# A change to a kernel

A Trainium2 kernel in raw Bass. Each change is traced through the code before it is run; then its result is given, and at the end why.

## The inputs

From the reference program:

~~~python
kernel_name = 'mk_adj_preln_d4_adj_128_13c5c0'
~~~

The reference program's inputs, by name, type and shape:

~~~text
x: float32 [32, 512, 128]
adj: float32 [512, 512]
L0_gnn_others_weight: float32 [128, 128]
L0_gnn_self_weight: float32 [128, 128]
L0_gnn_att_weight: float32 [256, 1]
L1_gnn_Wp: float32 [128, 128]
L1_gnn_bp: float32 [128]
L1_gnn_a_src: float32 [128]
L1_gnn_a_dst: float32 [128]
L1_gnn_gat_g: float32 [128]
L1_gnn_gat_b: float32 [128]
L1_gnn_eps: float32 [1]
L1_gnn_W1: float32 [128, 128]
L1_gnn_b1: float32 [128]
L1_gnn_mlp_g: float32 [128]
L1_gnn_mlp_b: float32 [128]
L1_gnn_W2: float32 [128, 128]
L1_gnn_b2: float32 [128]
L2_gnn_W: float32 [128, 128]
L2_gnn_a: float32 [256, 1]
L2_gnn_bias: float32 [128]
L3_gnn_W: float32 [2, 128, 128]
L3_gnn_e: float32 [1, 256]
L3_gnn_bias: float32 [128]
~~~

## The kernel

This version passes the check below. Parts that the changes do not touch are left out, as marked.

~~~python
from contextlib import ExitStack
import concourse.bass as bass
from concourse import mybir
P = 128
ALU = mybir.AluOpType
ACT = mybir.ActivationFunctionType
F32 = mybir.dt.float32
F32R = mybir.dt.float32r
I32 = mybir.dt.int32
AX_X = mybir.AxisListType.X
NS = 6
G = 2
# ... lines 13 to 17 left out
STEPS = [
# ... lines 19 to 68 left out
    ("scale3", 0, "act"),
    ("norm3", 2, "pe act"),
    ("shift3", 0, "pool"),
    ("feat3", 4, "pe act dve"),
    ("agg3", 2, "pe dve"),
# ... lines 74 to 80 stand in the diff
    ("ecover", 4, "pe dve"),
    ("evalue", 4, "pe dve"),
    ("emask", 0, "dve"),
    ("esoft", 0, "act dve"),
    ("eturn", 4, "pe act dve"),
]
TURNS = {
    "pe": ("gggg0110101020g2120012413240303410101033114040511522553305120232123223032304143130550100001110404151"
           "4214515042454505252101321322624224226736676743472662373343234433643474684867688646786758757383757785"
           "84838848854595599599655a6a99a56a6a79799699669769657a56656a777787a78776b6ab8abb8aa67b78aab8b889798ba8"
           "bacb8cbb8c9b9dadadbc8c89dd9899ca9aaaca99ade9aecaccdeeccbcedbdcdeedb9dbdde9e9bebeebbcbecefbfffafbbcdf"
           "cfdaafffdffdfcfccceccdecddcfdfeddedffbdeeefefeffebeecffdcffbdcedfefef"),
    "act": ("g0110g2021g01244303011200341105501103015142021303221023021351033012001014114250542403105245402215314"
           "512243563222446372573644622372343473346443688668747668537537655638847748854788599755596aa9686a659798"
# ... lines 95 to 105 stand in the diff
}
HOMES = ("0123456701234567012347056123412341235641702356415670415067125304304356717204356072071241207431256074"
         "3612543612354072361546150723461341634613461507234615072346150723461613450726712345016273473273250164"
         "7324732432473501647235021364721364507213607452136260745264051372640513762517640325031725031371250303"
         "0643071625642565307615423073067306713540276540465270413040410310652743103146527652703140314652703146"
# ... lines 111 to 117 left out
def wide(ap):
    return ap.to_broadcast([ap.shape[0], P])
def repeat(ap, n):
    return ap.unsqueeze(1).to_broadcast([ap.shape[0], n, ap.shape[1]])
def gnn_kernel(nc, x, adj, Wo_d, Ws_d, att0_d, Wp_d, bp_d, asrc_d, adst_d, gatg_d, gatb_d, eps_d, W1_d, b1_d,
               mlpg_d, mlpb_d, W2_d, b2_d, Wq_d, att2_d, bias2_d, W3_d, e_d, bias3_d, out):
    B, N, F = x.shape
    T = N // P
    TG = T * G
    HALF = T // 2
    WD = F + 2
    GROUPS = B // G
    NE = e_d.shape[1]
    MB = NE // P
    assert F == P and G == 2 and T == 4 and B % G == 0 and TG * F == 1024
    ctx = ExitStack()
    with ctx:
        def sb(name, shape, dt=F32, stack=ctx):
            return stack.enter_context(nc.sbuf_tensor(name, shape, dt))
        def sem(name):
            return ctx.enter_context(nc.semaphore(name))
        ps = [ctx.enter_context(nc.psum_tensor(f"ps{i}", [P, 1024], F32)) for i in range(4)]
        ident = sb("ident", [P, P])
        ones = sb("ones", [P, P])
        minus_half = sb("minus_half", [P, TG])
        adj_top = sb("adj_top", [P, HALF, N], F32R)
        maskT = sb("maskT", [P, T, N], F32R)
# ... lines 145 to 147 left out
        gin_hi = sb("gin_hi", [P, T, N], F32R)
        gin_lo = sb("gin_lo", [P, T, P], F32R)
# ... lines 150 to 157 left out
        pick = sb("pick", [P, P], F32R)
        bias_p = sb("bias_p", [P, WD], F32R)
        bias_1 = sb("bias_1", [P, F], F32R)
        bias_2 = sb("bias_2", [P, F], F32R)
# ... lines 162 to 167 left out
        share8 = sb("share8", [P, TG])
        loaded = {n: sem("loaded_" + n) for n in ("weights", "vectors", "rest")}
        adj_loaded = sem("adj_loaded")
        POOL_SETUP = 14
        POOL_IDENT = 10
        made = {n: sem("made_" + n) for n in (
            "pool", "adjn", "maskT", "turn", "WT_ps", "WT", "rowtot", "bprep", "wvec", "gin_hi", "counts",
            "off", "off_b", "off_col", "rowtot_b", "rank")}
        edge = {n: sem("edge_" + n) for n in ("rows", "at", "masked", "exp", "soft", "hi", "done")}
        dve_order = sem("dve_order")
        act_order = sem("act_order")
        pool_order = sem("pool_order")
        order = {}
        for e, turns in TURNS.items():
            todo = [(name for name, _, engines in steps if e in engines.split()) for steps in [STEPS] * GROUPS + [PREP]]
# ... lines 183 to 215 left out
        area = [ps[i // 2][:, N * (i % 2):N * (i % 2) + N] for i in range(BANKS)]
# ... lines 217 to 224 left out
        Y, LOW, HE, LOWB, HT, HI, ST, US, CD, CF, CE, CS, MX, SM, DS, HS, SR = ([] for _ in range(17))
# ... lines 226 to 248 left out
        with ExitStack() as sc:
# ... lines 250 to 255 left out
            bpcol, epscol = (sb(n, [P, 1], F32, sc) for n in ("bpcol", "epscol"))
            brow = sb("brow", [P, 3, F], F32, sc)
            bhi = sb("bhi", [P, 3, F], F32R, sc)
# ... lines 259 to 262 left out
            epsd = sb("epsd", [P, P], F32, sc)
            diagg = sb("diagg", [P, T, P], F32, sc)
            small = sb("small", [P, 8], F32, sc)
            wv = sb("wv", [P, 8], F32, sc)
            chi = sb("chi", [P, 1], F32R, sc)
# ... lines 268 to 271 left out
        with ExitStack() as sc:
# ... lines 273 to 278 left out
            rank = sb("rank", [P, T, N], F32R, sc)
            row_of = sb("row_of", [P, MB, N], F32R, sc)
            row_ofT = sb("row_ofT", [P, T, NE], F32R, sc)
            at = sb("at", [P, MB, N], F32R, sc)
            e_at_hi = sb("e_at_hi", [P, MB, N], F32R, sc)
            e_at_lo = sb("e_at_lo", [P, MB, N], F32R, sc)
            rowtot_b = sb("rowtot_b", [P, N], F32, sc)
            off_b = sb("off_b", [P, N], F32, sc)
            cntrep = sb("cntrep", [P, T, P], F32R, sc)
            below = sb("below", [P, T, NE], F32, sc)
            e255 = sb("e255", [P, 1], F32, sc)
            e_col = sb("e_col", [P, MB], F32, sc)
            e_hi = sb("e_hi", [P, MB], F32R, sc)
            e_lo = sb("e_lo", [P, MB], F32R, sc)
            m_int = sb("m_int", [P, NE], I32, sc)
            mc_int = sb("mc_int", [P, MB], I32, sc)
            m_row = sb("m_row", [P, NE], F32, sc)
            m_col = sb("m_col", [P, MB], F32, sc)
            cnt_row = sb("cnt_row", [P, T], F32, sc)
            off_col = sb("off_col", [P, T], F32, sc)
            end_col = sb("end_col", [P, T], F32, sc)
# ... lines 300 to 312 left out
        S_SUM, S_DIF, S_Q, S_DD, S_VAR, S_MEAN, S_RSTD, S_INV, S_RS, S_A, S_B, S_Z, S_SHIFT = range(13)
# ... lines 314 to 329 left out
        VECTORS = [(brow[p0:p0 + 1, k, :], v.partition_broadcast(1)) for p0 in (0, 32)
                   for k, v in enumerate((bp_d, b1_d, b2_d))] + [
                   (epscol[:], eps_d.partition_broadcast(P)),
                   *[(e_col[:, m:m + 1], column(e_d[0, m * P:(m + 1) * P])) for m in range(MB)]]
# ... lines 334 to 337 left out
        def rstd_of(pool, link, s, inv):
            TT, TS = nc.gpsimd.tensor_tensor, nc.gpsimd.tensor_scalar
            sm, st = SM[s], ST[s]
            TT(sm[:, S_DIF, :], st[:, :, 1], st[:, :, 4], ALU.subtract)
            TT(sm[:, S_Q, :], st[:, :, 2], st[:, :, 5], ALU.add)
            link(TT(sm[:, S_SUM, :], st[:, :, 1], st[:, :, 4], ALU.add))
            TT(sm[:, S_DD, :], sm[:, S_DIF, :], sm[:, S_DIF, :], ALU.mult)
            TS(sm[:, S_Q, :], sm[:, S_Q, :], 4.0 / F, 0.0 if inv else 4.0 * LN_EPS, ALU.mult, ALU.add)
            link(TS(sm[:, S_MEAN, :], sm[:, S_SUM, :], -0.5, None, ALU.mult))
            link(TT(sm[:, S_VAR, :], sm[:, S_Q, :], sm[:, S_DD, :], ALU.add))
            if inv:
                link(TT(sm[:, S_VAR, :], sm[:, S_VAR, :], sm[:, S_INV, :], ALU.mult))
                link(TT(sm[:, S_VAR, :], sm[:, S_VAR, :], sm[:, S_INV, :], ALU.mult))
                link(TS(sm[:, S_VAR, :], sm[:, S_VAR, :], 4.0 * LN_EPS, None, ALU.add))
            link(TT(sm[:, S_RSTD, :], sm[:, S_VAR, :], minus_half[:], ALU.pow))
            if inv:
                link(TT(sm[:, S_RSTD, :], sm[:, S_RSTD, :], sm[:, S_INV, :], ALU.mult))
            link(TS(sm[:, S_RSTD, :], sm[:, S_RSTD, :], 2.0, None, ALU.mult))
            return TT(sm[:, S_SHIFT, :], sm[:, S_RSTD, :], sm[:, S_MEAN, :], ALU.mult)
        def scaled(dst, src, s, func):
            for n in range(TG):
                a = nc.scalar.activation(dst[:, n, 0:F], src[:, n, 0:F], func, scale=SM[s][:, S_RSTD, n:n + 1],
                                         bias=SM[s][:, S_SHIFT, n:n + 1])
            return a
        with nc.Block() as block:
            @block.sync
            def _(sp):
# ... lines 365 to 370 left out
                for dst, src in REST:
                    sp.dma_start(dst, src).then_inc(loaded["rest"], 16)
                for s in taken:
                    sp.sem_inc(s, 1)
                for s in sig["stored"]:
                    sp.sem_inc(s, 16)
                sp.wait_ge(loaded["rest"], 16 * len(REST))
            @block.gpsimd
            def _(pool):
                nc.gpsimd.memset(ident[:], 0.0).then_inc(made["pool"], 1)
                nc.gpsimd.memset(ones[:], 1.0).then_inc(made["pool"], 1)
# ... lines 382 to 384 left out
                for zeros in (pick, bias_p, bias_1, bias_2):
                    nc.gpsimd.memset(zeros[:].bitcast(F32), 0.0).then_inc(made["pool"], 1)
                pool.wait_ge(made["pool"], 9)
                nc.gpsimd.affine_select(out=ident[:], in_=ident[:], compare_op=ALU.not_equal, fill=1.0, base=0,
                                        pattern=[[-1, P]], channel_multiplier=1).then_inc(made["pool"], 1)
                nc.gpsimd.affine_select(out=upper[:], in_=work1[:], compare_op=ALU.is_ge, fill=0.0, base=0,
                                        pattern=[[-P, T], [1, N]], channel_multiplier=-1).then_inc(made["pool"], 1)
                nc.gpsimd.affine_select(out=strict[:], in_=work1[:], compare_op=ALU.is_gt, fill=0.0, base=0,
                                        pattern=[[-P, T], [1, N]], channel_multiplier=-1).then_inc(made["pool"], 1)
                nc.gpsimd.iota(m_int[:], [[1, NE]], base=0, channel_multiplier=0).then_inc(made["pool"], 1)
                nc.gpsimd.iota(mc_int[:], [[P, MB]], base=0, channel_multiplier=1).then_inc(made["pool"], 1)
                order = [0]
                def link(ins):
# ... lines 398 to 403 stand in the diff
            @block.tensor
            def _(pe):
                T_, MM = nc.tensor.transpose, nc.tensor.matmul
                pe.wait_ge(made["adjn"], 1)
                pe.wait_ge(made["pool"], POOL_IDENT)
                for j in range(T):
                    for i in range(T):
                        o = (j % 2) * N + i * P
                        mm = T_(ps[j // 2][:, o:o + P], adjn[:, i, j * P:(j + 1) * P].bitcast(F32), ident[:])
                    if j % 2 == 1:
                        mm.then_inc(made["turn"], 1)
                pe.wait_ge(loaded["weights"], 16 * len(WEIGHTS))
                for n, w in enumerate((Wo, feat1w, feat2w)):
                    mm = T_(ps[2][:, N + n * P:N + (n + 1) * P], w[:, 0:F], ident[:])
# ... lines 418 to 420 left out
                for k in range(T):
                    mm = MM(ps[3][:, N:2 * N], cntrep[:, k, :], strict[:, k, :], start=(k == 0), stop=(k == T - 1))
                mm.then_inc(made["off"], 1)
                pe.wait_ge(made["maskT"], 2)
                for j in range(T):
                    mm = MM(ps[3][:, 0:N], ones_r[:], maskT[:, j, :], start=(j == 0), stop=(j == T - 1))
                mm.then_inc(made["rowtot"], 1)
                pe.wait_ge(made["bprep"], 1)
                pe.wait_ge(made["WT"], 1)
                MM(ps[2][:, 384:386], WoT[:], att0[:], start=True, stop=True)
# ... lines 431 to 446 stand in the diff
                for dst, src in WEIGHTS:
                    act.dma_start(dst, src).then_inc(loaded["weights"], 16)
                for dst, src in VECTORS:
                    act.dma_start(dst, src).then_inc(loaded["vectors"], 16)
                for h in range(2):
                    act.wait_ge(made["turn"], h + 1)
                    for k in (2 * h, 2 * h + 1):
                        for c in range(2):
                            n = c * (N // 2)
                            o = (k % 2) * N + n
                            a = A(maskT[:, k, n:n + N // 2], ps[h][:, o:o + N // 2], ACT.Copy,
                                  accum_out=cnt_half[:, k, c:c + 1])
                    a.then_inc(made["maskT"], 1)
                act.wait_ge(made["WT_ps"], 1)
                for n, w in enumerate((WoT, WpT, WqT)):
                    a = A(w[:], ps[2][:, N + n * P:N + (n + 1) * P], ACT.Copy)
                a.then_inc(made["WT"], 1)
# ... lines 464 to 472 stand in the diff
            @block.vector
            def _(dve):
                V = nc.vector
                order = [0]
                def link(ins):
                    order[0] += 1
                    ins.then_inc(dve_order, 1)
                    dve.wait_ge(dve_order, order[0])
# ... lines 481 to 483 left out
                link(V.reduce_sum(cnt_row[:], adjn[:].bitcast(F32), AX_X))
                V.tensor_scalar(norow[:], cnt_row[:], 0.0, None, ALU.is_equal)
                dve.wait_ge(made["pool"], POOL_SETUP)
                for k in range(T):
                    a = V.tensor_scalar(cntrep[:, k, :], ones[:], cnt_row[:, k:k + 1], None, ALU.mult)
                a.then_inc(made["counts"], 1)
                dve.wait_ge(loaded["weights"], 16 * len(WEIGHTS))
                V.tensor_tensor(asum[:], asd[:, 0:1], asd[:, 1:2], ALU.add)
                V.tensor_scalar(bprep[:], ones[:], bpcol[:, 0:1], None, ALU.mult).then_inc(made["bprep"], 1)
                V.tensor_copy(adj_top[:], adjn[:, 0:HALF, :].bitcast(F32))
                V.tensor_copy(m_row[:], m_int[:])
                V.tensor_copy(m_col[:], mc_int[:])
                dve.wait_ge(made["maskT"], 2)
                mT = maskT[:].bitcast(F32)
                link(V.tensor_tensor(cnt_all[:], cnt_half[:, :, 0], cnt_half[:, :, 1], ALU.add))
                link(V.tensor_scalar(empty4[:], cnt_all[:], 0.0, None, ALU.is_equal))
                for k in range(T):
                    V.tensor_scalar(mask0b[:, k, :], mT[:, k, N // 2:N], empty4[:, k:k + 1], None, ALU.max)
# ... lines 502 to 504 left out
                V.tensor_copy(v8[0], l4)
                V.tensor_copy(v8[1], e4)
                V.tensor_scalar(v8[2], e4, -1.0, 1.0, ALU.mult, ALU.add)
                V.tensor_scalar(v8[3], e4, 1.0 / N, None, ALU.mult)
                dve.wait_ge(made["wvec"], 1)
                V.tensor_copy(wv[:, 6:7], ps[2][:, 390:391])
                link(V.tensor_copy(wv[:, 0:6], ps[2][:, 384:390]))
                V.tensor_tensor(wcols0[:, 0:1], wv[:, 0:1], wv[:, 1:2], ALU.add)
                V.tensor_copy(wcols0[:, 1:3], wv[:, 0:2])
                V.memset(wcols0[:, 3:4], 0.0)
                V.tensor_copy(feat1w[:, F:F + 1], wv[:, 3:4])
                V.tensor_copy(feat1w[:, F + 1:F + 2], wv[:, 2:3])
                V.tensor_copy(feat2w[:, F:F + 1], wv[:, 5:6])
                V.tensor_copy(feat2w[:, F + 1:F + 2], wv[:, 4:5])
# ... lines 519 to 527 stand in the diff
                for k, bias in enumerate((bias_p, bias_1, bias_2)):
                    V.tensor_copy(bias[0:1, 0:F], brow[0:1, k, :])
# ... lines 530 to 547 stand in the diff
            def _(sp):
                def load(u, s):
                    if u.group < NS // 2:
                        return
                    if u.group < NS:
                        sp.wait_ge(edge["done"], 1)
# ... lines 554 to 564 left out
            def _(pe):
                T_ = nc.tensor.transpose
                def MM(o, w, m, start, stop):
                    return nc.tensor.matmul(o, w, m, start=start, stop=stop, skip_group_check=True)
# ... lines 569 to 575 left out
                def turn_rows(u, name, s):
                    pe.wait_ge(sig["normed"][s], count(u.g, len(NORMED), nd_at[name]))
                    for b in range(G):
                        o, done = open_tile(u, name, s, b)
                        for t in range(T):
                            mm = T_(o[:, t * P:(t + 1) * P], Y[s][:, t * G + b, 0:F], ident[:])
# ... lines 582 to 584 left out
                def coef0(u, s):
# ... lines 586 to 588 left out
                    for t in range(HALF):
                        for odd in range(2):
                            for b in range(G):
                                c = 4 * ((t * 2 + odd) * G + b)
                                r0 = t * 2 * P + odd
                                mm = MM(o[:, c:c + 4], HT[s][:, b, r0:r0 + 2 * P - 1:2], wcols0[:], True, True)
                    mm.then_inc(done, 1)
                def coefb0(u, s):
                    pe.wait_ge(sig["by_pool"][s], count(u.g, 4, 0))
                    o, done = open_tile(u, "coefb0", s)
                    for k in range(T):
                        for t in range(HALF):
                            c = (t * 2 + k // HALF) * G
                            mm = MM(o[:, 2 * k * G:2 * (k + 1) * G], adj_top[:, t, k * P:(k + 1) * P],
                                    CS[s][:, :, c:c + G], t == 0, t == HALF - 1)
                    mm.then_inc(done, 1)
                def feat0(u, s):
                    for h in range(2):
                        o, done = open_tile(u, "feat0", s, h)
                        for tt in range(2):
                            for b in range(G):
                                c = (tt * G + b) * F
                                mm = MM(o[:, c:c + F], blk(s, b, 2 * h + tt), Wo[:], True, True)
# ... lines 612 to 715 left out
                def eoffm(u, s):
                    pe.wait_ge(edge["rows"], 1)
# ... lines 718 to 730 left out
                def espread(u, name, s, srcs, ready):
                    pe.wait_ge(edge["at"], ready)
# ... lines 733 to 738 left out
                def eturn(u, s):
                    pe.wait_ge(edge["soft"], 1)
# ... lines 741 to 745 left out
                def agg3(u, s):
                    if u.group < NS // 2:
                        pe.wait_ge(edge["done"], 1)
# ... lines 749 to 789 left out
            def _(act):
                A = nc.scalar.activation
# ... lines 792 to 808 left out
                def cmax0(u, s):
                    act.wait_ge(sig["extent"][s], count(u.g, 2, 1))
                    A(CE[s][:, 0:2 * TG], CF[s][:, 0:2 * TG], ACT.Exp)
                    A(CS[s][:, 0, :], CF[s][:, 0:TG], ACT.Exp).then_inc(sig["by_act"][s], 1)
                def split0(u, s):
                    act.wait_ge(sig["scaled"][s], count(u.g, 2, 0))
                    A(HI[s][:], YF[s], ACT.Copy).then_inc(sig["hi"][s], 1)
# ... lines 816 to 819 left out
                    A(HIB[:], VA[s], ACT.Copy).then_inc(sig["hi"][s], 1)
                def top(u, name, s):
                    n = ATT[name[-1]]
                    act.wait_ge(sig["range"][s], count(u.g, 4, 2 * n + 1))
                    A(HE[s][:, :, F:F + 1], CF[s][:, 0:TG].unsqueeze(2), ACT.Exp, scale=0.2).then_inc(weigh_order, 1)
                    A(CE[s][:, TG:2 * TG], CF[s][:, TG:2 * TG], ACT.Exp, scale=-0.8).then_inc(sig["dexp"][s], 1)
                    A(CE[s][:, 0:TG], CF[s][:, 0:TG], ACT.Exp, scale=0.8).then_inc(sig["dexp"][s], 1)
# ... lines 827 to 840 left out
                def collect(u, name, s, b):
                    att = name.replace("collect", "att")
                    y = Y[s][:].rearrange("p (t b) c -> p t b c", b=G)
                    for h in range(2):
                        o, read = filled(u, att, s, h)
                        A(y[:, 2 * h:2 * h + 2, b, 0:F + 1], o.rearrange("p (t c) -> p t c", c=2 * P)[:, :, 0:F + 1],
                          ACT.Copy).then_inc(read, 1)
                def gatl1(u, s):
                    act.wait_ge(sig["gated"][s], count(u.g, 3, 0))
                    A(HI[s][:], VA[s], ACT.Relu).then_inc(sig["hi"][s], 1)
                def gin1(u, s):
                    for b in range(G):
                        o, read = filled(u, "gin1", s, b)
                        A(HT[s][:, b, :], o, ACT.Copy).then_inc(read, 1)
                def mlpa1(u, s):
                    for h in range(2):
                        o, read = filled(u, "mlpa1", s, h)
                        A(Y[s][:, 4 * h:4 * h + 4, 0:F], o.rearrange("p (r f) -> p r f", f=F), ACT.Copy).then_inc(read, 1)
                def elu2(u, s):
                    act.wait_ge(sig["gated"][s], count(u.g, 3, 2))
                    A(VA[s], YF[s], ACT.Exp).then_inc(sig["by_act"][s], 1)
                def feat3(u, s):
                    for t in range(T):
# ... lines 864 to 866 left out
                        A(HI[s][:, t * G:(t + 1) * G, :], v[:, :, F:2 * F], ACT.Copy).then_inc(sig["hi"][s], 1)
                def eedge(u, s):
                    act.wait_ge(edge["rows"], 1)
                    for m in range(MB):
                        o, read = filled(u, "eedge", s, m)
                        A(at[:, m, :], o, ACT.Copy).then_inc(read, 1)
                def esoft(u, s):
                    act.wait_ge(edge["masked"], 1)
                    for i in range(T):
                        a = A(work[:, i, :], v3[:, i, :], ACT.Exp, bias=rmax[:, i:i + 1], accum_out=rsum[:, i:i + 1])
                    a.then_inc(edge["exp"], 1)
                def eturn(u, s):
                    for j in range(T):
                        slot, k = u.tile("eturn", j)
                        act.wait_ge(full[slot], k + 1)
                        A(a3_hi[:, j, :], area[slot], ACT.Copy).then_inc(edge["hi"], 1)
# ... lines 883 to 910 left out
            def _(pool):
                TT, TS = nc.gpsimd.tensor_tensor, nc.gpsimd.tensor_scalar
                order = [0]
                def link(ins):
                    order[0] += 1
                    ins.then_inc(pool_order, 1)
                    pool.wait_ge(pool_order, order[0])
# ... lines 918 to 920 left out
                def coefp0(u, s):
# ... lines 922 to 928 left out
                    TT(SM[s][:, S_B, :], SM[s][:, S_B, :], empty8[:], ALU.add).then_inc(sig["by_pool"][s], 1)
                def low0(u, s):
                    pool.wait_ge(sig["hi"][s], count(u.g, len(HIS), HIS["b0"]))
                    TT(LOB[s], VA[s], HIB[:].bitcast(F32), ALU.subtract).then_inc(sig["by_pool"][s], 1)
                def mean2(u, s):
# ... lines 934 to 938 left out
                    TT(m, m, repeat(bias2[:], TG), ALU.add).then_inc(sig["by_pool"][s], 1)
                def shift3(u, s):
                    pool.wait_ge(sig["normed"][s], count(u.g, len(NORMED), nd_at["norm3"]))
                    TT(X[s][:], X[s][:], repeat(bias3[:], TG), ALU.add).then_inc(sig["by_pool"][s], 1)
# ... lines 943 to 953 left out
            def _(dve):
                V = nc.vector
                order = [0]
                def link(ins):
                    order[0] += 1
                    ins.then_inc(dve_order, 1)
                    dve.wait_ge(dve_order, order[0])
# ... lines 961 to 991 left out
                def cmax0(u, s):
# ... lines 993 to 1002 left out
                    V.tensor_tensor(CF[s][:, 12:16].rearrange("p (t b) -> p t b", b=G), d, mk,
                                    ALU.subtract).then_inc(sig["extent"][s], 1)
# ... lines 1005 to 1021 left out
                def split0(u, s):
# ... lines 1023 to 1027 left out
                    for h in range(2):
                        o, read = filled(u, "feat0", s, h)
                        v, r = o.rearrange("p (r f) -> p r f", f=F), slice(4 * h, 4 * h + 4)
                        V.tensor_tensor(VA[s][:, r, :], v, bcast(SM[s][:, S_B, r], F), ALU.mult).then_inc(read, 1)
                        read_by_act(u, "feat0", s, h)
                    dve.sem_inc(sig["scaled"][s], 1)
                def low0(u, s):
                    dve.wait_ge(sig["hi"][s], count(u.g, len(HIS), HIS["a0"]))
                    V.tensor_tensor(LO[s], YF[s], HI[s][:].bitcast(F32), ALU.subtract).then_inc(sig["lo"][s], 1)
# ... lines 1037 to 1049 left out
                def self0(u, s):
# ... lines 1051 to 1054 left out
                    V.tensor_tensor(xt, xt, repeat(o[:, 0:G * F], HALF), ALU.add).then_inc(read, 1)
                    read_by_act(u, "self0", s, 0)
                    for n, h in ((1, 1), (2, 0)):
                        o, read = filled(u, "self0", s, n)
                        r = slice(4 * h, 4 * h + 4)
                        V.tensor_tensor(X[s][:, r, :], X[s][:, r, :], o.rearrange("p (r f) -> p r f", f=F),
                                        ALU.add).then_inc(read, 1)
# ... lines 1062 to 1072 left out
                def top(u, name, s):
# ... lines 1074 to 1078 left out
                    V.tensor_tensor(cf[:, 0], ds[:, :, :, 0], repeat(MX[s][:, 2:4], T), ALU.subtract)
                    for b in range(G):
                        a = V.tensor_scalar(cf[:, 1, :, b], ds[:, :, b, 1], MX[s][:, 2 + b:3 + b], 0.0, ALU.add, ALU.max)
                    a.then_inc(sig["range"][s], 1)
                def attend(u, name, s, b):
# ... lines 1084 to 1090 left out
                    for j in range(T):
                        c = j * G + b
                        a = V.scalar_tensor_tensor(out=PT[r][:, j, :], in0=o, scalar=CE[s][:, c:c + 1],
                                                   in1=maskT[:, j, :].bitcast(F32), op0=ALU.max, op1=ALU.mult)
                    a.then_inc(p_full[r], 1)
                    dve.wait_ge(p_full[r], u.matrix(name)[1] + 1)
                    dve.sem_inc(read, 1)
# ... lines 1098 to 1102 left out
                def gat1(u, s):
                    dve.wait_ge(sig["normed"][s], count(u.g, len(NORMED), nd_at["gat1"]))
                    link(V.tensor_tensor(VA[s], VA[s], repeat(gat_g[:], TG), ALU.mult))
                    V.tensor_tensor(VA[s], VA[s], repeat(gat_b[:], TG), ALU.add).then_inc(sig["gated"][s], 1)
                def gatl1(u, s):
                    dve.wait_ge(sig["hi"][s], count(u.g, len(HIS), HIS["1"]))
                    V.scalar_tensor_tensor(out=LO[s], in0=VA[s], scalar=0.0, in1=HI[s][:].bitcast(F32),
                                           op0=ALU.max, op1=ALU.subtract).then_inc(sig["lo"][s], 1)
# ... lines 1111 to 1114 left out
                def mlpc1(u, s):
                    for h in range(2):
                        o, read = filled(u, "mlpc1", s, h)
                        r = slice(4 * h, 4 * h + 4)
                        V.scalar_tensor_tensor(out=YF[s][:, r, :], in0=VA[s][:, r, :], scalar=0.0,
                                               in1=o.rearrange("p (r f) -> p r f", f=F), op0=ALU.max,
                                               op1=ALU.add).then_inc(read, 1)
                        read_by_act(u, "mlpc1", s, h)
                    link(V.scalar_tensor_tensor(out=X[s][:], in0=YF[s], scalar=0.0, in1=X[s][:], op0=ALU.max,
                                                op1=ALU.add))
                def elud2(u, s, b):
                    dve.wait_ge(sig["by_pool"][s], count(u.g, 4, 2))
                    base = HT[s][:].rearrange("p b n -> p (b n)").rearrange("p (r f) -> p r f", f=F)
                    for h in range(2):
# ... lines 1129 to 1133 left out
                        for tt in range(2):
                            n = (2 * h + tt) * G + b
                            a = V.scalar_tensor_tensor(out=Y[s][:, n, 0:F], in0=v[:, tt, 0:F],
                                                       scalar=SM[s][:, S_INV, n:n + 1], in1=base[:, n, :], op0=ALU.mult,
                                                       op1=ALU.add)
                        a.then_inc(read, 1)
                    for h in range(2):
                        read_by_act(u, "att2" + "ab"[b], s, h)
                    dve.sem_inc(sig["gated"][s], 1)
                def elu2(u, s):
                    dve.wait_ge(sig["by_act"][s], count(u.g, 2, 1))
                    link(V.scalar_tensor_tensor(out=VA[s], in0=VA[s], scalar=1.0, in1=X[s][:], op0=ALU.min,
# ... lines 1146 to 1166 stand in the diff
                                           op0=ALU.mult, op1=ALU.add).then_inc(read, 1)
                    read_by_act(u, "eoffm", s)
                    link(V.tensor_scalar(m_loc[:], m_loc[:], 1.0, None, ALU.add))
                    for m in range(MB):
                        read_by_act(u, "eedge", s, m)
                        o, read = filled(u, "eedge", s, MB + m)
                        V.scalar_tensor_tensor(out=at[:, m, :], in0=o, scalar=m_loc[:, m:m + 1],
                                               in1=at[:, m, :].bitcast(F32), op0=ALU.is_equal,
                                               op1=ALU.mult).then_inc(read, 1)
                    for m in range(MB):
                        read_by_act(u, "eedge", s, MB + m)
                    dve.sem_inc(edge["at"], 1)
                    for m in range(MB):
                        for dst, src in ((e_at_hi, e_hi), (e_at_lo, e_lo)):
                            a = V.tensor_scalar(dst[:, m, :], at[:, m, :].bitcast(F32), src[:, m:m + 1].bitcast(F32),
                                                None, ALU.mult)
                    a.then_inc(edge["at"], 1)
                def ecover(u, s):
                    for i in range(T):
                        o, read = filled(u, "ecover", s, i)
                        V.tensor_tensor(v3[:, i, :], adjn[:, i, :].bitcast(F32), o, ALU.subtract).then_inc(read, 1)
                def evalue(u, s):
                    for i in range(T):
                        read_by_act(u, "ecover", s, i)
                    for i in range(T):
                        o, read = filled(u, "evalue", s, i)
                        V.scalar_tensor_tensor(out=v3[:, i, :], in0=v3[:, i, :], scalar=e255[:, 0:1], in1=o,
                                               op0=ALU.mult, op1=ALU.add).then_inc(read, 1)
                def emask(u, s):
                    link(V.tensor_scalar(work[:], adjn[:].bitcast(F32), -1.0, -NEG, ALU.add, ALU.mult))
                    for i in range(T):
                        read_by_act(u, "evalue", s, i)
                    link(V.tensor_tensor(v3[:], v3[:], work[:], ALU.add))
                    link(V.reduce_max(rmax[:], v3[:], AX_X))
                    V.tensor_scalar(rmax[:], rmax[:], -1.0, None, ALU.mult).then_inc(edge["masked"], 1)
                def esoft(u, s):
                    dve.wait_ge(edge["exp"], 1)
                    link(V.reciprocal(rinv[:], rsum[:]))
                    link(V.tensor_tensor(v3[:], work[:], bcast(rinv[:], N), ALU.mult))
                    for i in range(T):
                        a = V.tensor_tensor(diagv[:, i, :], v3[:, i, i * P:(i + 1) * P], ident[:], ALU.mult)
                    link(a)
                    V.reduce_sum(diag3[:], diagv[:], AX_X)
                    for i in range(T):
                        a = V.tensor_tensor(v3[:, i, i * P:(i + 1) * P], v3[:, i, i * P:(i + 1) * P], diagv[:, i, :],
                                            ALU.subtract)
                    a.then_inc(edge["soft"], 1)
                def eturn(u, s):
                    for j in range(T):
                        dve.wait_ge(edge["hi"], j + 1)
                        o, read = filled(u, "eturn", s, j)
                        V.tensor_tensor(a3_lo[:, j, :], o, a3_hi[:, j, :].bitcast(F32), ALU.subtract).then_inc(read, 1)
                    for j in range(T):
                        read_by_act(u, "eturn", s, j)
                    dve.sem_inc(edge["done"], 1)
                def feat3(u, s):
                    if u.group < NS // 2:
                        dve.wait_ge(edge["done"], 1)
                    dve.wait_ge(sig["by_pool"][s], count(u.g, 4, 3))
                    for t in range(T):
# ... lines 1227 to 1229 left out
                        a = V.tensor_tensor(LO[s][:, r, :], v[:, :, F:2 * F], HI[s][:, r, :].bitcast(F32), ALU.subtract)
                        if t == T - 1:
                            a.then_inc(sig["lo"][s], 1)
                        V.scalar_tensor_tensor(out=X[s][:, r, :], in0=v[:, :, 0:F], scalar=diag3[:, t:t + 1],
                                               in1=X[s][:, r, :], op0=ALU.mult, op1=ALU.add).then_inc(taken[slot], 1)
                def agg3(u, s):
                    for h in range(2):
                        read_by_act(u, "feat3", s, 2 * h)
                        read_by_act(u, "feat3", s, 2 * h + 1)
                        o, read = filled(u, "agg3", s, h)
                        r = slice(4 * h, 4 * h + 4)
                        V.tensor_tensor(X[s][:, r, :], X[s][:, r, :], o.rearrange("p (r f) -> p r f", f=F),
                                        ALU.add).then_inc(read, 1)
# ... lines 1243 to 1249 stand in the diff
                    "gat1": gat1, "gatl1": gatl1, "mlps1": mlps1, "mlpc1": mlpc1, "elu2": elu2,
                    "feat3": feat3, "agg3": agg3,
                    "feat1": lambda u, s: feat(u, "feat1", s),
                    "feat2": lambda u, s: feat(u, "feat2", s),
# ... lines 1254 to 1268 left out
def kernel(**inputs):
# ... lines 1270 to 1279 left out
    for i, (shape, dtype) in enumerate(_OUTS):
# ... lines 1281 to 1286 left out
~~~

## The check

Each version is built for the chip and then run in the instruction-level simulator with its race detector on. The run must end, and the outputs must be finite and agree with the reference within bounds. A version can fail by a data race, a semaphore race, a deadlock, NaN or inf, wrong values, a read of memory that it has not written, or a refusal by the build. The simulator fills memory that was never written with NaN and refuses most reads of bytes that still belong to an earlier tile.

## Change 1, to the kernel above

~~~diff
--- before.py
+++ after.py
@@ -74,7 +74,6 @@
     ("store", 0, "sp"),
 ]
 PREP = [
-    ("erow", 0, "dve"),
     ("eoffm", 1, "pe"),
     ("eedge", 4, "pe act"),
     ("eat", 0, "dve"),
@@ -95,11 +94,11 @@
            "76699a76956765957997776a87ab866b6788baa77878baaa889ab9b8caac9bbd98ada8cbb898d9cab99a9adaabeeccc9cbed"
            "dcabe9cddbbce9ded9bcbeebbbcdfecfaedfacfcbdedaffdfdfcceffcdcecdeffecfdfdedffbbeedffeeefffbcdcedfcdefe"
            "fef"),
-    "dve": ("g102gggg1010g0g0204131120001112234504032110330411041520352201313355422022331330045241134555000101200"
-           "2414001145151412553042230451615422372242262627667633446652737673233434834764438677866484388674785788"
-           "6736585783884987455799a9595956a99a98566a55799a99a6866775966a596aa77b667787767ab7ab988a6abbbc7ba8bb8a"
-           "a7988bdab8cb8b889d9caabdcc8d9dc89bca9eacd9cad9aa9becca9ddce9ceeebddceeeddbabd9cae9ecbebfebdcffbffdbb"
-           "fbefccffadeaffffddebcfcccefcfcdcdfdededffcddeedffeebeeffeffefcfddcbefef"),
+    "dve": ("102gggg1010g0g02041311200011122345040321103304110415203522013133554220223313300452411345550001012002"
+           "4140011451514125530422304516154223722422626276676334466527376732334348347644386778664843886747857886"
+           "736585783884987455799a9595956a99a98566a55799a99a6866775966a596aa77b667787767ab7ab988a6abbbc7ba8bb8aa"
+           "7988bdab8cb8b889d9caabdcc8d9dc89bca9eacd9cad9aa9becca9ddce9ceeebddceeeddbabd9cae9ecbebfebdcffbffdbbf"
+           "befccffadeaffffddebcfcccefcfcdcdfdededffcddeedffeebeeffeffefcfddcbefef"),
     "pool": ("01201043120153240135234010521430510021421562374626234736847783865384547989a596a96755a679ab67687b87bc"
            "ab98da89c8adbcae9cdde9ebc9ebdabfcfafefdcdfcebfdefcdbecfdefef"),
     "sp": ("403510617228394a5b6c7d8e9fadcbef"),
@@ -398,6 +397,21 @@
                     order[0] += 1
                     ins.then_inc(pool_order, 1)
                     pool.wait_ge(pool_order, order[0])
+                TT, TS, copy = nc.gpsimd.tensor_tensor, nc.gpsimd.tensor_scalar, nc.gpsimd.tensor_copy
+                mT = maskT[:].bitcast(F32)
+                pool.wait_ge(loaded["vectors"], 16 * len(VECTORS))
+                link(TS(small[:, 0:1], epscol[:], 1.0, None, ALU.add))
+                link(TT(epsd[:], ident[:], wide(small[:, 0:1]), ALU.mult))
+                pool.wait_ge(made["maskT"], 2)
+                for k in range(T):
+                    a = TT(diagg[:, k, :], mT[:, k, k * P:(k + 1) * P], epsd[:], ALU.add)
+                link(a)
+                pool.wait_ge(made["gin_hi"], 1)
+                for k in range(T):
+                    a = copy(gin_hi[:, k, k * P:(k + 1) * P], diagg[:, k, :])
+                link(a)
+                for k in range(T):
+                    TT(gin_lo[:, k, :], diagg[:, k, :], gin_hi[:, k, k * P:(k + 1) * P].bitcast(F32), ALU.subtract)
                 pool.wait_ge(loaded["rest"], 16 * len(REST))
                 nc.gpsimd.tensor_scalar(bias3[:], bias3[:], -1.0, None, ALU.add)
                 pool.sem_clear(pool_order)
@@ -431,16 +445,16 @@
                 MM(ps[2][:, 386:388], WpT[:], asd[:], start=True, stop=True)
                 MM(ps[2][:, 388:390], WqT[:], att2[:], start=True, stop=True)
                 MM(ps[2][:, 390:391], bprep[:], asum[:], start=True, stop=True).then_inc(made["wvec"], 1)
+                pe.wait_ge(made["off_b"], 1)
+                for i in range(T):
+                    mm = MM(ps[2][:, N + 400 + i:N + 401 + i], off_b[:, i * P:(i + 1) * P], ident[:, 0:1], start=True, stop=True)
+                mm.then_inc(made["off_col"], 1)
                 for i in range(T):
                     for j in range(T):
                         mm = MM(ps[i // 2][:, (i % 2) * N:(i % 2 + 1) * N], maskT[:, j, i * P:(i + 1) * P],
                                 upper[:, j, :], start=(j == 0), stop=(j == T - 1))
                     if i % 2 == 1:
                         mm.then_inc(made["rank"], 1)
-                pe.wait_ge(made["off_b"], 1)
-                for i in range(T):
-                    mm = MM(ps[2][:, N + 400 + i:N + 401 + i], off_b[:, i * P:(i + 1) * P], ident[:, 0:1], start=True, stop=True)
-                mm.then_inc(made["off_col"], 1)
             @block.scalar
             def _(act):
                 A = nc.scalar.activation
@@ -464,9 +478,9 @@
                 act.wait_ge(made["off"], 1)
                 A(off_b[:], ps[3][:, N:2 * N], ACT.Copy).then_inc(made["off_b"], 1)
                 act.wait_ge(made["maskT"], 2)
+                act.wait_ge(made["rowtot"], 1)
+                A(rowtot_b[:], ps[3][:, 0:N], ACT.Copy).then_inc(made["rowtot_b"], 1)
                 A(gin_hi[:], maskT[:].bitcast(F32), ACT.Copy).then_inc(made["gin_hi"], 1)
-                act.wait_ge(made["rowtot"], 1)
-                A(rowtot_b[:], ps[3][:, 0:N], ACT.Copy)
                 for h in range(2):
                     act.wait_ge(made["rank"], h + 1)
                     A(rank[:, 2 * h:2 * h + 2, :], ps[h][:].rearrange("p (a n) -> p a n", a=2), ACT.Copy)
@@ -519,9 +533,7 @@
                 dve.wait_ge(loaded["vectors"], 16 * len(VECTORS))
                 V.tensor_copy(e_hi[:], e_col[:])
                 V.tensor_copy(bhi[32:33], brow[32:33])
-                V.tensor_copy(chi[:], wv[:, 6:7])
-                link(V.tensor_scalar(small[:, 0:1], epscol[:], 1.0, None, ALU.add))
-                link(V.tensor_scalar(epsd[:], ident[:], small[:, 0:1], None, ALU.mult))
+                link(V.tensor_copy(chi[:], wv[:, 6:7]))
                 V.tensor_tensor(e_lo[:], e_col[:], e_hi[:].bitcast(F32), ALU.subtract)
                 for p0 in (0, 32):
                     V.tensor_copy(pick[p0:p0 + 1, :], ones[p0:p0 + 1, :])
@@ -530,18 +542,24 @@
                     V.tensor_tensor(bias[32:33, 0:F], brow[32:33, k, :], bhi[32:33, k, :].bitcast(F32), ALU.subtract)
                 V.tensor_copy(bias_p[0:1, F + 1:F + 2], wv[0:1, 6:7])
                 V.tensor_tensor(bias_p[32:33, F + 1:F + 2], wv[32:33, 6:7], chi[32:33, :].bitcast(F32), ALU.subtract)
-                for k in range(T):
-                    a = V.tensor_tensor(diagg[:, k, :], mT[:, k, k * P:(k + 1) * P], epsd[:], ALU.add)
+                dve.wait_ge(made["off_col"], 1)
+                link(V.tensor_copy(off_col[:], ps[2][:, N + 400:N + 400 + T]))
+                dve.wait_ge(made["off_b"], 1)
+                dve.wait_ge(made["rowtot_b"], 1)
+                V.tensor_tensor(end_col[:], off_col[:], cnt_row[:], ALU.add)
+                link(V.tensor_tensor(rowtot_b[:], rowtot_b[:], off_b[:], ALU.add))
+                for i in range(T):
+                    V.tensor_scalar(below[:, i, :], m_row[:], end_col[:, i:i + 1], None, ALU.is_ge)
+                for m in range(MB):
+                    a = V.tensor_scalar(at[:, m, :], rowtot_b[:], m_col[:, m:m + 1], None, ALU.is_le)
                 link(a)
-                dve.wait_ge(made["gin_hi"], 1)
-                for k in range(T):
-                    a = V.tensor_copy(gin_hi[:, k, k * P:(k + 1) * P], diagg[:, k, :])
-                link(a)
-                for k in range(T):
-                    V.tensor_tensor(gin_lo[:, k, :], diagg[:, k, :], gin_hi[:, k, k * P:(k + 1) * P].bitcast(F32),
-                                    ALU.subtract)
-                dve.wait_ge(made["off_col"], 1)
-                V.tensor_copy(off_col[:], ps[2][:, N + 400:N + 400 + T])
+                for i in range(T):
+                    V.scalar_tensor_tensor(out=row_ofT[:, i, :], in0=m_row[:], scalar=off_col[:, i:i + 1],
+                                           in1=below[:, i, :], op0=ALU.is_ge, op1=ALU.subtract)
+                for m in range(MB):
+                    a = V.scalar_tensor_tensor(out=row_of[:, m, :], in0=off_b[:], scalar=m_col[:, m:m + 1],
+                                               in1=at[:, m, :].bitcast(F32), op0=ALU.is_le, op1=ALU.subtract)
+                a.then_inc(edge["rows"], 1)
                 dve.sem_clear(dve_order)
         with nc.Block() as block:
             @block.sync
@@ -1146,21 +1164,6 @@
                                                 op1=ALU.add))
                     link(V.scalar_tensor_tensor(out=X[s][:], in0=YF[s], scalar=0.0, in1=VA[s], op0=ALU.max,
                                                 op1=ALU.add))
-                def erow(u, s):
-                    V.tensor_tensor(end_col[:], off_col[:], cnt_row[:], ALU.add)
-                    link(V.tensor_tensor(rowtot_b[:], rowtot_b[:], off_b[:], ALU.add))
-                    for i in range(T):
-                        V.tensor_scalar(below[:, i, :], m_row[:], end_col[:, i:i + 1], None, ALU.is_ge)
-                    for m in range(MB):
-                        a = V.tensor_scalar(at[:, m, :], rowtot_b[:], m_col[:, m:m + 1], None, ALU.is_le)
-                    link(a)
-                    for i in range(T):
-                        V.scalar_tensor_tensor(out=row_ofT[:, i, :], in0=m_row[:], scalar=off_col[:, i:i + 1],
-                                               in1=below[:, i, :], op0=ALU.is_ge, op1=ALU.subtract)
-                    for m in range(MB):
-                        a = V.scalar_tensor_tensor(out=row_of[:, m, :], in0=off_b[:], scalar=m_col[:, m:m + 1],
-                                                   in1=at[:, m, :].bitcast(F32), op0=ALU.is_le, op1=ALU.subtract)
-                    a.then_inc(edge["rows"], 1)
                 def eat(u, s):
                     o, read = filled(u, "eoffm", s)
                     V.scalar_tensor_tensor(out=m_loc[:], in0=o[:, 0:MB], scalar=-1.0, in1=m_col[:],
@@ -1243,7 +1246,7 @@
                         read_by_act(u, "agg3", s, h)
                     dve.sem_inc(sig["result"][s], 1)
                 run = {
-                    "erow": erow, "eat": eat, "ecover": ecover, "evalue": evalue, "emask": emask,
+                    "eat": eat, "ecover": ecover, "evalue": evalue, "emask": emask,
                     "esoft": esoft, "eturn": eturn,
                     "stat0": stat0, "stat1": stat, "stat2": stat, "stat3": stat, "coef0": coef0, "cmax0": cmax0,
                     "coefb0": coefb0, "split0": split0, "low0": low0, "agg0": agg0, "self0": self0, "gats1": gats1,
~~~

### Trace

1. The hunks, in order.
   - `PREP` loses `("erow", 0, "dve")`.
   - `TURNS["dve"]` loses its leading `g` and is rewrapped.
   - The setup pool block gains `small`, `epsd`, `diagg`, the diagonal of `gin_hi`, and `gin_lo`, with `pool_order` links.
   - The PE computes `off_col` (`ps[2]` columns 912 to 915) before the rank matmuls (`ps[0]`, `ps[1]`).
   - ScalarE copies `rowtot_b` before `gin_hi` and adds an increment on `made["rowtot_b"]`.
   - VectorE setup links `chi`, drops the eps and diagonal work, and takes the old `erow` body with waits on `off_b` and `rowtot_b`.
   - `erow` is deleted in the main block and in `run`.

2. Turn counts. `PREP` names "dve" for `eat`, `ecover`, `evalue`, `emask`, `esoft` and `eturn`, which is 6. The new string begins `102gggg1010g0g0`, and its `g` count is 4+1+1 = 6. Before, it was 7 of 7. At the wrap, the old first line ends `...000101200` and the next begins `2414`; the new first line ends `...0001012002` and the next begins `4140`. The tail still ends `cbefef`. The first group turn is now `eat`, whose input tile comes from the PE's `eoffm`.

3. Could `eoffm` hang? It has `pe.wait_ge(edge["rows"], 1)`. The increment is now `a.then_inc(edge["rows"], 1)` on the last `row_of` instruction of setup. The only clear printed after it is `dve.sem_clear(dve_order)`, another semaphore. The value 1 therefore persists into the main block, where the PE and ScalarE's `eedge` wait for it.

4. Setup waits, as a possible cycle. The PE issues the offset matmuls (`off`), then `rowtot`, waits for `bprep` and `WT`, issues `wvec`, then waits `off_b`. ScalarE gives `WT`, waits `off`, gives `off_b`, waits `rowtot`, gives `rowtot_b`, gives `gin_hi`, then waits `rank`. `off` and `rowtot` both precede the PE's new wait on `off_b`. VectorE gives `bprep` before it waits for `vectors`, `off_col`, `off_b` or `rowtot_b`. Pool waits `vectors`, `maskT` 2 and `gin_hi` 1, none of which needs the new pool work. The chain has no cycle.

5. PSUM banks. `ps[2]` spans two banks; columns 512 to 1023 form the second. `WT_ps` used columns 512 to 895 there, and ScalarE read them before `made["WT"]`, for which the PE waited. Columns 912 to 915 then belong to the PE until `off_col`. Each `start=True` clears bits over the bank, not data, as the Trainium skill's PSUM page states, and each of the four columns is a complete product. VectorE may read `ps[2][:, 384:391]` meanwhile, which is the first bank. After `off_col` the PE writes only `ps[0]` and `ps[1]`, whose `maskT` source ScalarE has finished reading (`pe.wait_ge(made["maskT"], 2)`). ScalarE reads `ps[3][:, 0:N]` after `rowtot`. No two engines meet in a bank.

6. Pool: is `ident` complete when `TT(epsd[:], ident[:], wide(small[:, 0:1]), ALU.mult)` reads it? The select that writes `ident` carries count 10 and nothing waits on that value here. The first `link` waits for the later `TS` on `small`. The PSUM page calls the GpSimd queue strict FIFO, while the GPSIMD page warns that cores are not ordered with each other. Here the awaited instruction is later and its increment needs all eight cores, each of which takes instructions in order; each core also reads its own partitions. The same link covers `ident`.

7. Pool operands. All are SBUF, so the ban on PSUM for GpSimd is not touched. `epscol` waits on `16 * len(VECTORS)`. `mT` blocks k=0, k=1..2 and k=3 cover columns 0:128, 128:384 and 384:512, after `maskT` 2. `epsd` is not linked by accident: its own `link` precedes the `diagg` loop. `diagg` is linked, then `gin_hi` 1 orders ScalarE's full write before the four diagonal copies, which are linked before `gin_lo` reads them. Four links give `pool_order` 1 to 4, all awaited before `sem_clear(pool_order)`.

8. Did VectorE's removed part hold up something else? The `link` on `chi` is later than the copies of `e_hi` and `bhi`, so it still covers `e_lo`, `bias[32:33]` and `bias_p[32:33]`. VectorE's wait on `gin_hi` left together with all its `gin_hi` and `gin_lo` uses. No printed VectorE line reads `small[:, 0:1]`, `epsd` or `diagg` now.

9. The moved rows work. `off_col` is copied and linked, then `end_col` reads it; `cnt_row` was linked long before. `rowtot_b` is ScalarE's, awaited by `made["rowtot_b"]`; that name is in the `made` tuple. `off_b` is awaited directly. The link on the sum covers `end_col`. Then `below` for i=0..3 and `at` for every m are written, and `link(a)` comes before `row_ofT` and `row_of` read them. `m_row` and `m_col` precede several links. The PE only reads `off_b`, as VectorE does.

10. Could the early writes of `below`, `at`, `row_ofT` and `row_of` land on live setup tiles? `sc` is opened twice, so bytes may be reused between the scopes. The printed second scope also holds `cntrep`, `off_b` and `rank`, which setup already writes alongside the first scope's `wv` and `brow`. Lines 268 to 271, 273 to 278 and 300 to 312, which bear on placement, are left out. The question stays open, and nothing printed shows an overlap. The later overwrite of `at` by `eedge` is guarded by `act.wait_ge(edge["rows"], 1)`.

11. Arithmetic: the same operands and operators are used, only `ident` times `1+eps` is now a broadcast multiply, so values hold. `gin_lo` ends the pool's chain, and its first consumers are in the next Block.

12. Weighing. No certain fault was found. The riskiest new access is VectorE's in-place sum on `rowtot_b` in setup, closed by `dve.wait_ge(made["rowtot_b"], 1)`; the residual risk is the hidden placement of step 10. The forecast is that the version passes.

Verdict before the run: it passes the check (chance of passing: 85 in 100).

### Result

The version passed the check.

## Why change 1 passed

A near version failed with a data race:

~~~text
RaceCondition: Serialization hazard (Pool instruction with Q7 core 2 reading SBUF partitions 32-47 then Pool instruction with Q7 core 0 reading SBUF partitions 32-47): the earlier instruction is Pool instruction #20 and engine Pool is only synchronized with Pool instructions through #13 when the current instruction issues; two Q7 cores both reading, or both writing, the same 16 SBUF partitions at the same time can corrupt data and hang the Pool engine (seen on trn2 hardware). Make the Pool engine wait for the earlier instruction's completion before it issues the current one.
Earlier instruction:
[cut]
~~~

From that version to this one (the hunks that bear on the fault; 2 others are left out):

~~~diff
--- before.py
+++ after.py
@@ -401,23 +401,10 @@
                 mT = maskT[:].bitcast(F32)
                 pool.wait_ge(loaded["vectors"], 16 * len(VECTORS))
-                TS(small[:, 0:1], epscol[:], 1.0, None, ALU.add)
-                copy(bhi[32:33], brow[32:33])
-                for p0 in (0, 32):
-                    copy(pick[p0:p0 + 1, :], ones[p0:p0 + 1, :])
-                for k, bias in enumerate((bias_p, bias_1, bias_2)):
-                    a = copy(bias[0:1, 0:F], brow[0:1, k, :])
-                link(a)
-                TT(epsd[:], ident[:], wide(small[:, 0:1]), ALU.mult)
-                for k, bias in enumerate((bias_p, bias_1, bias_2)):
-                    a = TT(bias[32:33, 0:F], brow[32:33, k, :], bhi[32:33, k, :].bitcast(F32), ALU.subtract)
-                link(a)
+                link(TS(small[:, 0:1], epscol[:], 1.0, None, ALU.add))
+                link(TT(epsd[:], ident[:], wide(small[:, 0:1]), ALU.mult))
                 pool.wait_ge(made["maskT"], 2)
                 for k in range(T):
                     a = TT(diagg[:, k, :], mT[:, k, k * P:(k + 1) * P], epsd[:], ALU.add)
                 link(a)
-                pool.wait_ge(made["wv"], 1)
-                copy(chi[:], wv[:, 6:7])
-                link(copy(bias_p[0:1, F + 1:F + 2], wv[0:1, 6:7]))
-                TT(bias_p[32:33, F + 1:F + 2], wv[32:33, 6:7], chi[32:33, :].bitcast(F32), ALU.subtract)
                 pool.wait_ge(made["gin_hi"], 1)
                 for k in range(T):
@@ -545,9 +531,18 @@
                 V.tensor_copy(feat2w[:, F:F + 1], wv[:, 5:6])
                 V.tensor_copy(feat2w[:, F + 1:F + 2], wv[:, 4:5])
+                dve.wait_ge(loaded["vectors"], 16 * len(VECTORS))
+                V.tensor_copy(e_hi[:], e_col[:])
+                V.tensor_copy(bhi[32:33], brow[32:33])
+                link(V.tensor_copy(chi[:], wv[:, 6:7]))
+                V.tensor_tensor(e_lo[:], e_col[:], e_hi[:].bitcast(F32), ALU.subtract)
+                for p0 in (0, 32):
+                    V.tensor_copy(pick[p0:p0 + 1, :], ones[p0:p0 + 1, :])
+                for k, bias in enumerate((bias_p, bias_1, bias_2)):
+                    V.tensor_copy(bias[0:1, 0:F], brow[0:1, k, :])
+                    V.tensor_tensor(bias[32:33, 0:F], brow[32:33, k, :], bhi[32:33, k, :].bitcast(F32), ALU.subtract)
+                V.tensor_copy(bias_p[0:1, F + 1:F + 2], wv[0:1, 6:7])
+                V.tensor_tensor(bias_p[32:33, F + 1:F + 2], wv[32:33, 6:7], chi[32:33, :].bitcast(F32), ALU.subtract)
                 dve.wait_ge(made["off_col"], 1)
-                V.tensor_copy(off_col[:], ps[2][:, N + 400:N + 400 + T])
-                dve.wait_ge(loaded["vectors"], 16 * len(VECTORS))
-                link(V.tensor_copy(e_hi[:], e_col[:]))
-                V.tensor_tensor(e_lo[:], e_col[:], e_hi[:].bitcast(F32), ALU.subtract)
+                link(V.tensor_copy(off_col[:], ps[2][:, N + 400:N + 400 + T]))
                 dve.wait_ge(made["off_b"], 1)
                 dve.wait_ge(made["rowtot_b"], 1)
~~~

The easiest break is the setup work newly given to Pool. In a Pool compute instruction the Q7 cores are counted from the operand's start partition, so an operand starting at 32 gives core 0 the partitions that core 2 serves in a full-height instruction. Two cores reading, or both writing, the same 16 partitions need a completion wait between the instructions. That rule comes from the message; the core count is a settled fact.

Here every new Pool operand starts at partition 0, as in `link(TS(small[:, 0:1], epscol[:], 1.0, None, ALU.add))` and the `epsd`, `diagg`, `gin_hi` and `gin_lo` lines. Core k therefore meets only its own partitions. The rows at partition 32 stay on VectorE: `V.tensor_copy(bhi[32:33], brow[32:33])`, the `pick` copies and the `bias[32:33, 0:F]` subtraction.

The near version issued the unlinked full-height `TS(small[:, 0:1], epscol[:], 1.0, None, ALU.add)` and then `copy(bhi[32:33], brow[32:33])` on Pool. That is likely the reported pair: core 2 reading 32-47, then core 0 reading 32-47, with waits reaching only #13 while #20 was outstanding. The message as printed does not name the lines.

Data order holds through the four Pool links and, for the moved rows, through `dve.wait_ge(made["rowtot_b"], 1)` and `dve.wait_ge(made["off_b"], 1)`.

On a chip. No chip run of this version is shown, and a pass in the simulator leaves that open.

The trace in hindsight. The forecast was right. Steps 4, 7 and 9 carried it: no wait cycle, four `pool_order` links each awaited, and `rowtot_b` and `off_b` awaited before use. Step 6 touched the most fragile place with "each core also reads its own partitions", but never gave the reason, that all new Pool operands start at partition 0; step 12 named `rowtot_b` as the riskiest access instead. Step 10 left scope placement open because lines are left out; the pass settles that for the simulator. Step 11 puts the first consumers of `gin_lo` in the next Block, which also rests on lines left out.

To carry over. When setup work moves to Pool, list the start partition of every operand.
